# A change to a kernel

A Trainium2 kernel in raw Bass for eight cores. Each change is traced through the code before it is run; then its result is given, and at the end why.

## The inputs

From the reference program:

~~~python
kernel_name = 'mk_xattn_seq_d4_seqx_r4_b9c2e9'
~~~

The reference program's inputs, by name, type and shape, before any split over the cores:

~~~text
x: float32 [8, 256, 256]
ctx_768: float32 [8, 77, 192]
mask_BxS2_if1: int32 [8, 77]
L0_xattn_ln1_g: float32 [256]
L0_xattn_ln1_b: float32 [256]
L0_xattn_ln2_g: float32 [256]
L0_xattn_ln2_b: float32 [256]
L0_xattn_ln3_g: float32 [256]
L0_xattn_ln3_b: float32 [256]
L0_xattn_sa_wq: float32 [256, 1024]
L0_xattn_sa_wk: float32 [256, 1024]
L0_xattn_sa_wv: float32 [256, 1024]
L0_xattn_sa_wo: float32 [1024, 256]
L0_xattn_sa_bo: float32 [256]
L0_xattn_ca_wq: float32 [256, 1024]
L0_xattn_ca_wk: float32 [192, 1024]
L0_xattn_ca_wv: float32 [192, 1024]
L0_xattn_ca_wo: float32 [1024, 256]
L0_xattn_ca_bo: float32 [256]
L0_xattn_ff_w1: float32 [256, 2048]
L0_xattn_ff_b1: float32 [2048]
L0_xattn_ff_w2: float32 [1024, 256]
L0_xattn_ff_b2: float32 [256]
L1_xattn_wq1: float32 [1024, 256]
L1_xattn_wk1: float32 [1024, 256]
L1_xattn_wv1: float32 [1024, 256]
L1_xattn_wo1: float32 [256, 1024]
L1_xattn_bo1: float32 [256]
L1_xattn_wq2: float32 [1024, 256]
L1_xattn_wk2: float32 [1024, 192]
L1_xattn_wv2: float32 [1024, 192]
L1_xattn_wo2: float32 [256, 1024]
L1_xattn_bo2: float32 [256]
L1_xattn_w_geglu: float32 [2048, 256]
L1_xattn_b_geglu: float32 [2048]
L1_xattn_w_ffout: float32 [256, 1024]
L1_xattn_b_ffout: float32 [256]
L1_xattn_ln1_g: float32 [256]
L1_xattn_ln1_b: float32 [256]
L1_xattn_ln2_g: float32 [256]
L1_xattn_ln2_b: float32 [256]
L1_xattn_ln3_g: float32 [256]
L1_xattn_ln3_b: float32 [256]
L2_xattn_Wq: float32 [256, 2048]
L2_xattn_Wk: float32 [192, 2048]
L2_xattn_Wv: float32 [192, 2048]
L2_xattn_Wo: float32 [2048, 256]
L2_xattn_gamma: float32 [256]
L2_xattn_beta: float32 [256]
L3_xattn_ln1_g: float32 [256]
L3_xattn_ln1_b: float32 [256]
L3_xattn_ln2_g: float32 [256]
L3_xattn_ln2_b: float32 [256]
L3_xattn_ln3_g: float32 [256]
L3_xattn_ln3_b: float32 [256]
L3_xattn_Wq1: float32 [256, 1024]
L3_xattn_Wk1: float32 [256, 1024]
L3_xattn_Wv1: float32 [256, 1024]
L3_xattn_Wo1: float32 [1024, 256]
L3_xattn_bo1: float32 [256]
L3_xattn_Wq2: float32 [256, 1024]
L3_xattn_Wk2: float32 [192, 1024]
L3_xattn_Wv2: float32 [192, 1024]
L3_xattn_Wo2: float32 [1024, 256]
L3_xattn_bo2: float32 [256]
L3_xattn_Wff1: float32 [256, 2048]
L3_xattn_bff1: float32 [2048]
L3_xattn_Wff2: float32 [1024, 256]
L3_xattn_bff2: float32 [256]
~~~

## The kernel

This version passes the check below. Parts that the changes do not touch are left out, as marked.

~~~python
import numpy as np
import concourse.bass as bass
from concourse import mybir
F32 = mybir.dt.float32
F32R = mybir.dt.float32r
I32 = mybir.dt.int32
ALU = mybir.AluOpType
ACT = mybir.ActivationFunctionType
AX = mybir.AxisListType
P = 128
NCORES = 8
SEQ, DM = 256, 256
NKEY, DCTX = 77, 192
KEYP = NKEY + 1
HEADS, DH = 16, 64
DATT = HEADS * DH
SCALE = DH ** -0.5
PAIRS = HEADS // 2
DFF = 4 * DM
FFT = DFF // P
MHEADS, MDH = 8, 256
MPAIRS = MHEADS // 2
MSCALE = MDH ** -0.5
JT = SEQ // P
KT = DM // P
CROWS, CT = 96, DCTX // 96
CHUNK = 1024
NSLOT = 12
NSTAGE = 5
NWHOLE = 6
EPS = 1e-5
MASKED = 2.0 ** 127
BLOCKS = 3
PHASES = [("self", 0), ("cross", 0), ("ff", 0), ("self", 1), ("cross", 1), ("ff", 1), ("masked", 0),
          ("self", 2), ("cross", 2), ("ff", 2)]
MASKED_PHASE = 6
WARM_PRODUCTS = 5
IDLE_PRODUCTS = {8: 13, 9: 13}
EARLY_CONTEXT = MASKED_PHASE + 2
FOLD_AFTER = {1: 0, 2: 1, 4: 2, 5: 3}
FOLD_NAMES = ("MK", "MQ", "MV", "MO")
CHUNKS_OF = {
    "self": ["QK0", "V0", "QK1", "V1", "O0", "QK2", "QK3", "O1"],
    "cross": ["Q0", "O0", "Q1", "O1"],
    "ff": ["GA0", "GA1", "D0", "GA2", "GA3", "D1"],
    "masked": [],
}
CONTEXT = ["K0", "V0", "K1", "V1"]
SPLIT_NAMES = [(_g, _n) for _g, (_kind, _) in enumerate(PHASES) for _n in CHUNKS_OF[_kind]]
WHOLE_NAMES = []
# ... lines 51 to 55 left out
WHOLE_AFTER = {11: 1, 12: 1, 13: 1, 14: 1, 15: 1, 16: 1, 20: 1, 22: 2, 23: 1, 25: 1, 26: 3, 31: 4, 39: 3, 40: 1, 44: 3, 48: 3}
STREAM = []
# ... lines 58 to 61 left out
INDEX = {key: i for i, key in enumerate(STREAM)}
NCHUNKS = len(STREAM)
WHOLE = [INDEX[key] for key in WHOLE_NAMES]
SPLIT = [INDEX[key] for key in SPLIT_NAMES]
NTH = {i: n for part in (WHOLE, SPLIT) for n, i in enumerate(part)}
BY_VECTOR = SPLIT[0:3]
BY_POOL = SPLIT[3:]
BY_SCALAR = SPLIT[0:5]
SPLIT_BY = [13, 20, 25, 35, 40, 45, 48, 54, 54, 54]
def rows_of(i):
    g, name = STREAM[i]
    return CROWS if name[:2] in ("MK", "MV") or (PHASES[g][0] == "cross" and name[0] in "KV") else P
def build(nc, x_in, w_in, ctx_in, mask_in, ln_in, ffb_in, bias_in, mln_in, out):
    def sem(name):
        return nc.alloc_semaphore(name)
    def sb(name, shape, dtype=F32):
        return nc.alloc_sbuf_tensor(name, shape, dtype)
    def ps(name):
        return nc.alloc_psum_tensor(name, [P, 512], F32)
    X = sb("X", [P, JT, DM])
    W = sb("W", [P, NSLOT, 2, CHUNK], F32R)
# ... lines 83 to 98 left out
    qkh, qkl = sb("qkh", [P, 2, 512], F32R), sb("qkl", [P, 2, 512], F32R)
    qkT = sb("qkT", [P, 2, 512])
    V = sb("V", [P, JT, HEADS, DH])
# ... lines 102 to 106 left out
    sums, rsum = sb("sums", [P, 2, 4]), sb("rsum", [P, 2, 4])
    oTh, oTl = sb("oTh", [P, 2, SEQ], F32R), sb("oTl", [P, 2, SEQ], F32R)
    ctx = sb("ctx", [CROWS, CT, KEYP])
    maskint = sb("maskint", [1, NKEY], I32)
    mask32 = sb("mask32", [1, 2, KEYP])
    maskrow = sb("maskrow", [1, 2, KEYP], F32R)
    ones32, ones = sb("ones32", [1, P]), sb("ones", [1, P], F32R)
    warm = sb("warm", [P, 2])
    bankS = [ps("S0"), ps("S1")]
    bankT = [ps("T0"), ps("T1")]
    bankQ, bankO, bankM, bankA = ps("Q"), ps("O_ps"), ps("M"), ps("A")
    accum = bankA[:, :].rearrange("p (j d) -> p j d", j=JT)
    scorebank = [bankS[0], bankS[1], bankQ, bankO]
    headbank = [bankS[0], bankS[1], bankM]
    foldbank = {"cross": [bankS[0], bankT[0], bankS[0], bankS[1]], "ff": [bankO, bankQ, bankS[0], bankA],
                "last": [bankO, bankQ, bankT[0], bankA]}
    valuebank = [bankT[0], bankT[1], bankO, bankA]
    gatebank, upbank = [bankT[0], bankT[1], bankQ], [bankS[0], bankS[1], bankM]
    maskedbank = [bankM, bankT[1]]
    keybank = [bankQ, bankO]
    qkbank = [bankQ, bankM]
    x_loaded = [sem("x_loaded0"), sem("x_loaded1")]
    ln_loaded, ctx_loaded, ffb_loaded, mask_loaded, mln_loaded = [
        sem(n) for n in ("ln_loaded", "ctx_loaded", "ffb_loaded", "mask_loaded", "mln_loaded")]
    consts_made, mask_ready, warm_made = sem("consts_made"), sem("mask_ready"), sem("warm_made")
# ... lines 132 to 140 left out
    x_done, xb_done = sem("x_done"), sem("xb_done")
# ... lines 142 to 146 left out
    fold_ready, fold_done = sem("fold_ready"), sem("fold_done")
    S = {}
# ... lines 149 to 156 left out
        S[kind] = {n: sem(f"{kind}_{n}") for n in names.split()}
    went_on = {nc.gpsimd.engine: sem("pool_went_on"), nc.vector.engine: sem("dve_went_on")}
    def after(eng, semaphore, count):
        if count > 0:
            eng.wait_ge(semaphore, count)
    def hold(eng, semaphore, count):
        eng.wait_ge(semaphore, count)
        eng.sem_inc(went_on[eng.engine], 1)
    def norms(g):
        return sum(PHASES[i][0] != "masked" for i in range(g + 1))
# ... lines 167 to 179 left out
    def split_of(i):
        return (vector_split, 2 * BY_VECTOR.index(i) + 2) if i in BY_VECTOR else (pool_split, BY_POOL.index(i) + 1)
    def high(i):
        return W[0:rows_of(i), NTH[i] % NSLOT, 0, :]
    def low(i):
        return W[0:rows_of(i), NTH[i] % NSLOT, 1, :]
    def staged(i):
        return stage[0:rows_of(i), NTH[i] % NSTAGE, :]
    def stage_arrival(i):
        return stage_loaded[NTH[i] % NSTAGE], 16 * (NTH[i] // NSTAGE + 1)
    def whole(i):
        return W32[0:rows_of(i), NTH[i] % NWHOLE, :]
    def arrive(pe, g, name):
        i = INDEX[g, name]
        if i in WHOLE:
            pe.wait_ge(whole_loaded[NTH[i] % NWHOLE], 16 * (NTH[i] // NWHOLE + 1))
        else:
            pe.wait_ge(*split_of(i))
    def w_tile(g, name, lo, n):
        i = INDEX[g, name]
        return high(i)[:, lo:lo + n], low(i)[:, lo:lo + n]
    def whole_tile(g, name, lo, n):
        return whole(INDEX[g, name])[:, lo:lo + n]
    def product(o, lhs, rhs, start, stop, **kw):
        nc.tensor.matmul(o, lhs[0], rhs[0], start=start, stop=False, **kw)
        nc.tensor.matmul(o, lhs[0], rhs[1], start=False, stop=False, **kw)
        return nc.tensor.matmul(o, lhs[1], rhs[0], start=False, stop=stop, **kw)
    def product_early(pe, terms, late, high_there, low_there, starts=(0,), between=lambda: None):
        low_passes = []
        for n, (o, lhs, rhs, _) in enumerate(terms):
            if n < len(high_there):
                pe.wait_ge(*high_there[n])
            nc.tensor.matmul(o, lhs[0], rhs[0], start=(n in starts), stop=False, skip_group_check=True)
            nc.tensor.matmul(o, *((lhs[1], rhs[0]) if late else (lhs[0], rhs[1])), start=False, stop=False,
                             skip_group_check=True)
        between()
        for n, (o, lhs, rhs, last) in enumerate(terms):
            if n < len(low_there):
                pe.wait_ge(*low_there[n])
            low_passes.append(nc.tensor.matmul(o, *((lhs[0], rhs[1]) if late else (lhs[1], rhs[0])), start=False,
                                               stop=last, skip_group_check=True))
        return low_passes
    hT = [(hTh[:, k, :], hTl[:, k, :]) for k in range(KT)]
    def hT_there(g):
        return [[(hTh_by_act, norms(g)), (hTh_by_dve, norms(g))],
                [(hT_ready, KT * (norms(g) - 1) + k + 1) for k in range(KT)]]
    def hT_tokens(j):
        return [(hTh[:, k, j * P:(j + 1) * P], hTl[:, k, j * P:(j + 1) * P]) for k in range(KT)]
    def turnbank(g):
        return {"self": (bankM, bankS[1]), "cross": (bankT[0], bankT[1]), "ff": (bankM, bankQ),
                "masked": (bankM, bankT[1])}[PHASES[g][0]]
    def pe_turn_x(pe, g):
        masked = PHASES[g][0] == "masked"
        for _ in range(IDLE_PRODUCTS.get(g, 0)):
            nc.tensor.matmul(bankM[:, 0:P], ident[:, :], ident[:, :], start=True, stop=True)
        source = X if masked else xhat
        for k in range(KT):
            for j in range(JT):
                if k == 0:
                    if masked:
                        pe.wait_ge(x_done, JT * (g - 1) + j + 1)
                    else:
                        pe.wait_ge((xhat_ready, xhat_by_act)[j], norms(g))
                if k == 1 and g + 1 == EARLY_CONTEXT:
                    pe.wait_ge(S["cross"]["v_copied"], 2 * PHASES[EARLY_CONTEXT][1] + 1)
                t = nc.tensor.transpose(turnbank(g)[k][:, j * P:(j + 1) * P], source[:, j, k * P:(k + 1) * P],
                                        ident[:, :])
                if j == JT - 1:
                    t.then_inc(xT_ready, 1)
    def weigh_pair(pe, s, p, bank, heads, keys, values, there, at=0):
        for k, v in enumerate(values):
            for hh in range(2):
                if k == 0 and hh < len(there):
                    pe.wait_ge(*there[hh])
                m = nc.tensor.matmul(bank[hh * DH:(hh + 1) * DH, at:at + SEQ], v[:, 2 * p + hh, :],
                                     probT[0:keys, heads[hh][0], heads[hh][1] + k * SEQ:heads[hh][1] + (k + 1) * SEQ],
                                     start=(k == 0), stop=(k == len(values) - 1), skip_group_check=True)
        m.then_inc(s["o_ready"], 1)
    def o_project(pe, s, g, r, p):
        if p % 4 == 0:
            arrive(pe, g, f"O{p // 4}")
        if p == 0:
            after(pe, x_done, JT * g)
        rhs = w_tile(g, f"O{p // 4}", (p % 4) * DM, DM)
        terms = [(accum[:, j, :], [o[:, p % 2, j * P:(j + 1) * P] for o in (oTh, oTl)], rhs, p == PAIRS - 1)
                 for j in range(JT)]
        product_early(pe, terms, 0, [(s["o_high"], PAIRS * r + p + 1)], [(s["o_split"], PAIRS * r + p + 1)],
                      starts=(0,) if p == 0 else ())[-1].then_inc(s["o_step"], 1)
    def pe_self(pe, g):
        s, r = S["self"], PHASES[g][1]
        def qk(p):
            if p % 2 == 0 and INDEX[g, f"QK{p // 2}"] != BY_SCALAR[0]:
                arrive(pe, g, f"QK{p // 2}")
            if p > 0:
                pe.wait_ge(s["qk_split"], PAIRS * r + p)
            if p == 0:
                after(pe, fold_done, folded_before(g) - 1)
                if g + 1 == EARLY_CONTEXT:
                    pe.wait_ge(S["cross"]["k_copied"], 2 * r + 1)
            terms = [(bankQ[:, half * SEQ:(half + 1) * SEQ],
                      w_tile(g, f"QK{p // 2}", half * 512 + k * 256 + (p % 2) * P, P), hT[k], k == KT - 1)
                     for k in range(KT) for half in range(2)]
            if p == 0 and g == 0:
                for n, (q, h) in enumerate(((0, 0), (0, 1), (1, 0))):
                    for k in range(KT):
                        for half in range(2):
                            o, lhs, rhs, _ = terms[2 * k + half]
                            if n == 0 and k == 0:
                                pe.wait_ge(scalar_high, half + 1)
                            if n < 2 and half == 0:
                                pe.wait_ge(*hT_there(g)[n][k])
                            if n == 2 and k == 0:
                                pe.wait_ge(vector_split, half + 1)
                            m = nc.tensor.matmul(o, lhs[q], rhs[h], start=(n == 0 and k == 0 and half == 0),
                                                 stop=(n == 2 and k == KT - 1), skip_group_check=True)
                m.then_inc(s["qk_ready"], 1)
                return
            there = [[signal for signal in part for half in range(2)] for part in hT_there(g)] if p == 0 else ((), ())
            product_early(pe, terms, 1, *there)[-1].then_inc(s["qk_ready"], 1)
        def values(n):
            half, j = n // 2, n % 2
            if n == 0 and g == 0:
                pe.wait_ge(scalar_high, 2 * BY_SCALAR.index(INDEX[g, "V0"]) + 2)
                w = [w_tile(g, "V0", k * 512, 512) for k in range(KT)]
                for m, (h, q) in enumerate(((0, 0), (1, 0), (0, 1))):
                    for j in range(JT):
                        for k in range(KT):
                            if m == 2 and j == 0 and k == 0:
                                arrive(pe, g, "V0")
                            v = nc.tensor.matmul(valuebank[j][:, :], hT_tokens(j)[k][h], w[k][q], start=(m == 0 and k == 0),
                                                 stop=(m == 2 and k == KT - 1), skip_group_check=True)
                        if m == 2:
                            v.then_inc(s["v_ready"], 1)
                return
            if n == 1 and g == 0:
                return
            if j == 0:
                arrive(pe, g, f"V{half}")
            if n == 2 and g + 1 == EARLY_CONTEXT:
                pe.wait_ge(S["cross"]["k_copied"], 2 * r + 2)
            if n == 3:
                after(pe, fold_done, folded_before(g))
            for k in range(KT):
                m = product(valuebank[n][:, :], hT_tokens(j)[k], w_tile(g, f"V{half}", k * 512, 512),
                            start=(k == 0), stop=(k == KT - 1))
            m.then_inc(s["v_ready"], 1)
        def scores(p):
            pe.wait_ge(s["qk_high"], PAIRS * r + p + 1)
            if p == 0:
                after(pe, fold_done, folded_before(g))
                if g + 1 == EARLY_CONTEXT:
                    pe.wait_ge(S["cross"]["v_copied"], 2 * r + 2)
            else:
                pe.wait_ge(s["p_norm"], HEADS * r + 2 * p - 1)
            u = p % 2
            halves_ = [slice(0, DH), slice(DH, 2 * DH)]
            for n, (q, k) in enumerate(((qkh, qkh), (qkl, qkh), (qkh, qkl))):
                if n == 1:
                    pe.wait_ge(s["qk_split"], PAIRS * r + p + 1)
                for j in range(JT):
                    for hh, i in enumerate(halves_):
                        m = nc.tensor.matmul(headbank[(2 * p + hh) % 3][:, j * SEQ:(j + 1) * SEQ],
                                             q[i, u, j * P:(j + 1) * P], k[i, u, SEQ:2 * SEQ],
                                             start=(n == 0 and j == 0), stop=(n == 2), skip_group_check=True)
            m.then_inc(s["s_ready"], 1)
        def turn(h):
            pe.wait_ge(s["p_norm"], HEADS * r + h + 1)
            if h < 2:
                pe.wait_ge(s[("v_by_act", "v_by_dve")[h]], 2 * r + 1)
            else:
                pe.wait_ge(s[("pT_by_act", "pT_by_dve")[h % 2]], PAIRS * r + h // 2)
            for k in range(JT):
                for j in range(JT):
                    t = nc.tensor.transpose(bankT[h % 2][:, k * SEQ + j * P:k * SEQ + (j + 1) * P],
                                            prob[:, h % 2, j * SEQ + k * P:j * SEQ + (k + 1) * P],
                                            ident[:, :])
            t.then_inc(s["pT_ready"], 1)
        def weigh(p):
            after(pe, s["o_split"], PAIRS * r + p)
            if p == 0:
                pe.wait_ge(s["v_by_act"], 2 * r + 2)
                pe.wait_ge(s["v_by_dve"], 2 * r + 2)
            there = [(s[n], PAIRS * r + p + 1) for n in ("pT_by_act", "pT_by_dve")]
            weigh_pair(pe, s, p, bankO, [(0, 0), (1, 0)], P, [V[:, j, :, :] for j in range(JT)], there)
# ... lines 364 to 369 left out
        values(3)
        for p in range(PAIRS):
            if p + 1 < PAIRS:
                scores(p + 1)
            turn(2 * p)
            if p == PAIRS - 1:
                o_project(pe, s, g, r, PAIRS - 3)
            turn(2 * p + 1)
            if p + 2 < PAIRS:
                qk(p + 2)
            elif p + 2 == PAIRS and g + 1 != EARLY_CONTEXT:
                cross_keys(pe, g + 1, 0)
            if p >= 1 and p != PAIRS - 2:
                o_project(pe, s, g, r, p - 1)
            weigh(p)
        if g + 1 != EARLY_CONTEXT:
            cross_values(pe, g + 1, 0, (0,))
        o_project(pe, s, g, r, PAIRS - 1)
        if g + 1 != EARLY_CONTEXT:
            cross_values(pe, g + 1, 0, (1, 2, 3))
            cross_keys(pe, g + 1, 1)
        if g + 1 in FOLD_AFTER:
            fold_unit(pe, g + 1, 0, (0,))
        pe_turn_x(pe, g + 1)
        if g + 1 in FOLD_AFTER:
            fold_unit(pe, g + 1, 0, (1,))
    def cross_keys(pe, g, half):
        s, r = S["cross"], PHASES[g][1]
        arrive(pe, g, f"K{half}")
        if r == 0 and half == 0:
            pe.wait_ge(ctx_loaded, 16)
            pe.wait_ge(ctx_padded, 1)
        for i in range(4):
            for c in range(CT):
                m = nc.tensor.matmul(keybank[half][:, i * KEYP:(i + 1) * KEYP],
                                     whole_tile(g, f"K{half}", c * 512 + i * P, P), ctx[:, c, :],
                                     start=(c == 0), stop=(c == CT - 1))
        m.then_inc(s["k_ready"], 1)
    def cross_valuebank(g, half):
        return bankS[1] if half == 0 else bankS[0] if g == EARLY_CONTEXT else bankA
    def cross_values(pe, g, half, quarters=range(4)):
        s, r = S["cross"], PHASES[g][1]
        if 0 in quarters:
            arrive(pe, g, f"V{half}")
        for q in quarters:
            n, c = q // CT * SEQ, q % CT
            m = nc.tensor.matmul(cross_valuebank(g, half)[0:NKEY, n:n + SEQ], ctx[:, c, 0:NKEY],
                                 whole_tile(g, f"V{half}", c * 512 + n, SEQ), start=(c == 0), stop=(c == CT - 1))
        if 3 in quarters:
            m.then_inc(s["v_ready"], 1)
    def pe_cross(pe, g):
        s, r = S["cross"], PHASES[g][1]
        def query(p):
            if p % 4 == 0:
                arrive(pe, g, f"Q{p // 4}")
            after(pe, s["q_copied"], PAIRS * r + p - 1)
            terms = [(query_bank(p), w_tile(g, f"Q{p // 4}", k * 512 + (p % 4) * P, P), hT[k], k == KT - 1)
                     for k in range(KT)]
            low = product_early(pe, terms, 1, *(hT_there(g) if p == 0 else ((), ())))
            low[-1].then_inc(s["q_ready"], 1)
        def scores(p):
            if p in (0, PAIRS // 2):
                pe.wait_ge(s["k_copied"], 2 * r + 1 + p // (PAIRS // 2))
            if p >= 2:
                pe.wait_ge(s["p_norm"], PAIRS * r + p - 1)
            if p == 0 and g in FOLD_AFTER:
                pe.wait_ge(fold_done, folded_before(g) + 1)
            if p == 1:
                pe.wait_ge(s["v_copied"], 2 * r + 1)
            u = p % 2
            pe.wait_ge(s["q_copied"], PAIRS * r + p + 1)
            for j in range(JT):
                m = nc.tensor.matmul(bankS[u][:, j * 2 * KEYP:(j + 1) * 2 * KEYP], qkT[:, u, j * P:(j + 1) * P],
                                     kT[:, p, :, :].rearrange("p e c -> p (e c)"), start=True, stop=True)
            m.then_inc(s["s_ready"], 1)
        def turn(p):
            pe.wait_ge(s["p_norm"], PAIRS * r + p + 1)
            if p >= 2:
                pe.wait_ge(s["pT_copied"], PAIRS * r + p - 1)
            turn_quad(p % 2, bankT[p % 2]).then_inc(s["pT_ready"], 1)
        def weigh(p):
            after(pe, s["o_split"], PAIRS * r + p - p % 2)
            if p == 0:
                pe.wait_ge(s["v_copied"], 2 * r + 2)
                pe.wait_ge(s["k_copied"], 2 * r + 2)
            weigh_pair(pe, s, p, bankM if p == PAIRS - 1 else bankO, [(p % 2, 0), (p % 2, SEQ)], NKEY, [Vc[:, :, :]],
                       [(s["pT_copied"], PAIRS * r + p + 1)], 0 if p == PAIRS - 1 else p % 2 * SEQ)
        query(0)
        query(1)
        scores(0)
        query(2)
        scores(1)
        if g != EARLY_CONTEXT:
            pe.wait_ge(x_done, JT * g)
            cross_values(pe, g, 1)
        query(3)
        for a in range(0, PAIRS, 2):
            for p in (a, a + 1):
                if p + 2 < PAIRS:
                    scores(p + 2)
                turn(p)
# ... lines 471 to 484 left out
        pe_fold(pe, g)
    def query_bank(p):
        return qkbank[p % 2][:, 0:SEQ]
    def turn_quad(u, bank):
        for j in range(JT):
            for hh in range(2):
                i, o = 2 * j + hh, quad_of(j, hh)
                t = nc.tensor.transpose(bank[0:NKEY, o * P:(o + 1) * P], prob[:, u, i * NKEY:(i + 1) * NKEY], ident[:, :])
        return t
    def folded_before(g):
        return MPAIRS * sum(i < g for i in FOLD_AFTER)
    def fold_bank(g, u):
        return foldbank["last" if g + 1 == MASKED_PHASE else PHASES[g][0]][u]
    def fold_unit(pe, g, u, parts=(0, 1)):
# ... lines 499 to 502 left out
        bank = fold_bank(g, u)
        if bank is bankA:
            pe.wait_ge(x_done, JT * (g + 1))
        if stage_ > 0 and stage_ != 2:
            pe.wait_ge(fold_done, MPAIRS * (stage_ - 1) + u + 1)
        if stage_ in (0, 2):
            for i in range(4):
# ... lines 510 to 529 left out
    def pe_fold(pe, g):
        ahead = MPAIRS - 2 if g + 1 == MASKED_PHASE else MPAIRS - 1
        if g in FOLD_AFTER:
            for u in range(1, ahead):
                fold_unit(pe, g, u)
        if g + 1 < len(PHASES):
            pe_turn_x(pe, g + 1)
        if g in FOLD_AFTER:
            for u in range(ahead, MPAIRS):
                fold_unit(pe, g, u)
    def pe_ff(pe, g):
        s, r = S["ff"], PHASES[g][1]
        def up(i):
            if i % 2 == 0:
                arrive(pe, g, f"GA{i // 2}")
            after(pe, s["f_split"], FFT * r + i - 2)
            if i < 2:
                after(pe, fold_done, folded_before(g) - 1 + i)
            terms = [(bank[i % 3][:, 0:SEQ], w_tile(g, f"GA{i // 2}", half * 512 + k * 256 + (i % 2) * P, P), hT[k],
                      k == KT - 1) for half, bank in enumerate((gatebank, upbank)) for k in range(KT)]
            if i == 0:
                there = [[signal for signal in part for half in range(2)] for part in hT_there(g)]
                low = product_early(pe, [terms[half * KT + k] for k in range(KT) for half in range(2)], 1, *there,
                                    starts=(0, 1))
                low[-2].then_inc(s["g_ready"], 1)
            else:
                low = product_early(pe, terms[:KT], 1, (), ()) + product_early(pe, terms[KT:], 1, (), ())
                low[KT - 1].then_inc(s["g_ready"], 1)
            low[-1].then_inc(s["a_ready"], 1)
        def down(i):
            if i % 4 == 0:
                arrive(pe, g, f"D{i // 4}")
            if i == 0:
                after(pe, x_done, JT * g)
            rhs = w_tile(g, f"D{i // 4}", (i % 4) * DM, DM)
            terms = [(accum[:, j, :], [f[:, i % 2, j * P:(j + 1) * P] for f in (qkh, qkl)], rhs, i == FFT - 1)
                     for j in range(JT)]
            product_early(pe, terms, 0, [(s["f_high"], FFT * r + i + 1)], [(s["f_split"], FFT * r + i + 1)],
                          starts=(0,) if i == 0 else ())[-1].then_inc(s["f_step"], 1)
        up(0)
        up(1)
        for i in range(2, FFT):
            up(i)
            down(i - 2)
        if g in FOLD_AFTER:
            fold_unit(pe, g, 0)
        down(FFT - 2)
        down(FFT - 1)
        pe_fold(pe, g)
    def pe_masked(pe, g):
        s = S["masked"]
        def scores(u):
            if u == 0:
                pe.wait_ge(fold_done, MPAIRS * 2)
            for j in range(JT):
                o = scorebank[u][:, j * 2 * KEYP:(j + 1) * 2 * KEYP]
                for k in range(KT):
                    if u == 0 and j == 0:
                        pe.wait_ge((xT_by_act, xT_by_dve)[k], 1)
                    m = nc.tensor.matmul(o, xT[:, k, j * P:(j + 1) * P],
                                         mkT[:, 4 * u + 2 * k:4 * u + 2 * k + 2, :].rearrange("p i c -> p (i c)"),
                                         start=False, stop=(k == KT - 1), skip_group_check=True)
            m.then_inc(s["s_ready"], 1)
        def turn(u):
            pe.wait_ge(s["p_norm"], u + 1)
            if u == 1:
                pe.wait_ge(xT_by_dve, 1)
            after(pe, s["pT_copied"], u - 1)
            turn_quad(u % 2, maskedbank[u % 2]).then_inc(s["pT_ready"], 1)
        def weigh(u):
            if u == 0:
                pe.wait_ge(fold_done, MPAIRS * 4)
            pe.wait_ge(s["pT_copied"], u + 1)
            for j in range(JT):
                for hh in range(2):
                    i = quad_of(j, hh)
                    m = nc.tensor.matmul(accum[:, j, :], probT[0:NKEY, u % 2, i * P:(i + 1) * P],
                                         mv_[0:NKEY, (2 * u + hh) * MDH:(2 * u + hh + 1) * MDH],
                                         start=(u == 0 and j == 0 and hh == 0), stop=(u == MPAIRS - 1 and hh == 1),
                                         skip_group_check=True)
            m.then_inc(s["o_step"], 1)
        def mask(u):
            if u == 0:
                pe.wait_ge(mask_ready, 3)
            if u == 2:
                pe.wait_ge(fold_done, MPAIRS * 3 + 2)
            for j in range(JT):
                nc.tensor.matmul(scorebank[u][:, j * 2 * KEYP:(j + 1) * 2 * KEYP], ones[:, :],
                                 maskrow[:, :, :].rearrange("p e c -> p (e c)"), start=(j == 0), stop=False,
                                 skip_group_check=True)
        for u in range(MPAIRS):
            mask(u)
        scores(0)
        scores(1)
        scores(2)
        for u in range(MPAIRS):
            turn(u)
            if u + 3 < MPAIRS:
                scores(u + 3)
            if u >= 1:
                weigh(u - 1)
        weigh(MPAIRS - 1)
        cross_keys(pe, EARLY_CONTEXT, 0)
        cross_values(pe, EARLY_CONTEXT, 0)
        cross_keys(pe, EARLY_CONTEXT, 1)
        cross_values(pe, EARLY_CONTEXT, 1, (0, 1))
        pe_turn_x(pe, g + 1)
        cross_values(pe, EARLY_CONTEXT, 1, (2, 3))
    def copy(o, i):
        return nc.scalar.activation(o, i, ACT.Copy)
    def act_split(act, i, halves_=range(2)):
        for half in halves_:
            if half == 0:
                act.wait_ge(*stage_arrival(i))
            part = slice(half * CHUNK // 2, (half + 1) * CHUNK // 2)
            copy(high(i)[:, part], staged(i)[:, part]).then_inc(scalar_high, 1)
    def act_xhat(act, g):
        act.wait_ge(xhat_centred, norms(g))
        act.wait_ge(rstd_ready, g + 1)
        nc.scalar.activation(xhat[:, 1, :], xhat[:, 1, :], ACT.Copy, scale=rstd[:, 1:2]).then_inc(xhat_by_act, 1)
    def act_hT_high(act, g):
        n = norms(g)
        act.wait_ge(xT_ready, KT * g + 1)
        gain, offset = gain_of(g, 0)
        nc.scalar.activation(hTh[:, 0, :], turnbank(g)[0][:, 0:SEQ], ACT.Identity, scale=gain, bias=offset)\
            .then_inc(hTh_by_act, 1)
        act.wait_ge(hTh_by_dve, n)
        gain, offset = gain_of(g, 1)
        nc.scalar.activation(turnbank(g)[1][:, 0:SEQ], turnbank(g)[1][:, 0:SEQ], ACT.Identity, scale=gain, bias=offset)\
            .then_inc(hT32_by_act, 1)
    def act_x_copy(act, g):
        act.wait_ge(xT_ready, KT * g + 1)
        copy(xT[:, 0, :], turnbank(g)[0][:, 0:SEQ]).then_inc(xT_by_act, 1)
    def act_o_high(act, s, r, p, bank=bankO):
        act.wait_ge(s["o_ready"], PAIRS * r + p + 1)
        after(act, s["o_step"], PAIRS * r + p - 1)
        copy(oTh[:, p % 2, :], bank[:, 0:SEQ]).then_inc(s["o_high"], 1)
    def act_bias(act, g):
        n = norms(g) + 1
        if PHASES[g][0] != "masked" and n < norms(len(PHASES) - 1):
            after(act, xb_done, n - 1)
            act.dma_start(bias[:, n % 2, :], bias_in[n:n + 1, :].partition_broadcast(P)).then_inc(bias_loaded[n % 2], 16)
    def act_k_copy(act, r, half):
        s = S["cross"]
        if half == 0:
            act.wait_ge(keys_zeroed, 1)
        act.wait_ge(s["k_ready"], 2 * r + half + 1)
        for e in range(2):
            i = copy(*key_columns(half, e))
        i.then_inc(s["k_copied"], 1)
    def act_cross_v(act, g, half):
        s, r = S["cross"], PHASES[g][1]
        act.wait_ge(s["v_ready"], 2 * r + half + 1)
        copy(Vc[:, 8 * half:8 * half + 8, :], bank_pairs(cross_valuebank(g, half), NKEY)).then_inc(s["v_copied"], 1)
    def act_self(act, g):
        s, r = S["self"], PHASES[g][1]
        c = S["cross"]
        def qk_high(p):
            act.wait_ge(s["qk_ready"], PAIRS * r + p + 1)
            after(act, s["s_ready"], PAIRS * r + p - 1)
            nc.scalar.activation(qkh[:, p % 2, 0:SEQ], bankQ[:, 0:SEQ], ACT.Copy, scale=SCALE)
            copy(qkh[:, p % 2, SEQ:512], bankQ[:, SEQ:512]).then_inc(s["qk_high"], 1)
        def v_copy(n):
            half, j = n // 2, n % 2
            act.wait_ge(s["v_ready"], 4 * r + n + 1)
            copy(value_columns(P, j, half), bank_pairs(valuebank[n], P)).then_inc(s["v_by_act"], 1)
        def exps(h):
            act.wait_ge(s["max_ready"], HEADS * r + h + 1)
            u, hh = h // 2 % 2, h % 2
            bank = headbank[h % 3]
            for j in range(JT):
                e = nc.scalar.activation(bank[:, j * SEQ:(j + 1) * SEQ],
                                         bank[:, j * SEQ:(j + 1) * SEQ], ACT.Exp,
                                         bias=negmax[:, hh, j:j + 1], accum_out=sums[:, u, 2 * hh + j:2 * hh + j + 1])
            e.then_inc(s["exp_done"], 1)
        def pT_copy(h):
            act.wait_ge(s["pT_ready"], HEADS * r + h + 1)
            after(act, s["o_ready"], PAIRS * r + h // 2)
            copy(probT[:, h % 2, :], bankT[h % 2][:, :]).then_inc(s["pT_by_act"], 1)
        qk_high(0)
        if g == 0:
# ... lines 711 to 740 left out
    def value_columns(keys, j, half):
        return V[0:keys, j, 8 * half:8 * half + 8, :]
    def bank_pairs(bank, keys):
        return bank[0:keys, :].rearrange("p (i d) -> p i d", i=8)
    def key_columns(half, e):
        rows_ = slice(e * DH, (e + 1) * DH)
        return (kT[rows_, half * 4:(half + 1) * 4, e, :],
                keybank[half][rows_, 0:4 * KEYP].rearrange("p (i c) -> p i c", i=4))
    def act_cross(act, g):
        s, r = S["cross"], PHASES[g][1]
        def q_copy(p):
            act.wait_ge(s["q_ready"], PAIRS * r + p + 1)
            after(act, s["s_ready"], PAIRS * r + p - 1)
            nc.scalar.activation(qkT[:, p % 2, 0:SEQ], query_bank(p), ACT.Copy, scale=SCALE)\
                .then_inc(s["q_copied"], 1)
        def exps(p):
            act.wait_ge(s["max_ready"], PAIRS * r + p + 1)
            for j in range(JT):
                e = exp_tiles(p % 2, bankS[p % 2], j)
            e.then_inc(s["exp_done"], 1)
        def group_high(a):
            act.wait_ge(s["o_ready"], PAIRS * r + a + 2)
            after(act, s["o_step"], PAIRS * r + a)
            copy(oTh[:, :, :].rearrange("p u t -> p (u t)"), bankO[:, :]).then_inc(s["o_high"], 2)
        q_copy(0)
        q_copy(1)
# ... lines 767 to 781 left out
        def last_high():
            act_o_high(act, s, r, PAIRS - 2)
            act_o_high(act, s, r, PAIRS - 1, bankM)
        act_fold(act, g, last_high, ACT.Gelu)
        act_bias(act, g)
    def exp_tiles(u, bank, j):
        for hh in range(2):
            i = 2 * j + hh
            scores = bank[:, i * KEYP:i * KEYP + NKEY]
            e = nc.scalar.activation(scores, scores, ACT.Exp, bias=negmax[:, u, i:i + 1], accum_out=sums[:, u, i:i + 1])
        return e
    def quad_of(j, hh):
        return 2 * hh + j
    def act_fold_copy(act, g, u):
        stage_ = FOLD_AFTER[g]
        act.wait_ge(fold_ready, MPAIRS * stage_ + u + 1)
        source = fold_bank(g, u)
        if stage_ == 3:
            i = copy(mv_[:, 512 * u:512 * (u + 1)], source[0:KEYP, :])
        else:
            i = nc.scalar.activation((mkT if stage_ == 1 else foldT)[:, 4 * u:4 * u + 4, :],
                                     source[:, 0:4 * KEYP].rearrange("p (i c) -> p i c", i=4), ACT.Copy,
                                     scale=MSCALE if stage_ == 1 else 1.0)
        i.then_inc(fold_done, 1)
    def act_fold(act, g, before_last=lambda: None, table=None):
        def load_table():
            if table is not None:
                nc.scalar.activation(warm[:, 1:2], warm[:, 0:1], table)
        def fold_copy(u):
            act_fold_copy(act, g, u)
# ... lines 812 to 826 left out
    def act_ff(act, g):
# ... lines 828 to 830 left out
        def gelu(i):
            act.wait_ge(s["g_ready"], FFT * r + i + 1)
            after(act, s["f_ready"], FFT * r + i - 1)
            nc.scalar.activation(prob[:, i % 2, 0:SEQ], gatebank[i % 3][:, 0:SEQ], ACT.Gelu,
                                 bias=ffb[:, r, FFT + i:FFT + i + 1]).then_inc(s["gelu_done"], 1)
        def f_high(i):
            act.wait_ge(s["f_ready"], FFT * r + i + 1)
            after(act, s["f_step"], FFT * r + i - 1)
            copy(qkh[:, i % 2, 0:SEQ], upbank[i % 3][:, 0:SEQ]).then_inc(s["f_high"], 1)
        for i in range(FFT):
            gelu(i)
# ... lines 842 to 846 left out
        def exps(u):
            act.wait_ge(s["max_ready"], u + 1)
            for j in range(JT):
                e = exp_tiles(u % 2, scorebank[u], j)
            e.then_inc(s["exp_done"], 1)
# ... lines 852 to 859 left out
    def minus(o, a, high_):
        return nc.vector.tensor_tensor(o, a, high_.bitcast(F32), ALU.subtract)
    def dve_split(dve, i, halves_=range(2)):
        for half in halves_:
            dve.wait_ge(scalar_high, 2 * BY_SCALAR.index(i) + half + 1)
            part = slice(half * CHUNK // 2, (half + 1) * CHUNK // 2)
            minus(low(i)[:, part], staged(i)[:, part], high(i)[:, part]).then_inc(vector_split, 1)
    def dve_stats(dve, n, written):
        for j in range(JT):
            hold(dve, *written(j))
            nc.vector.bn_stats(bnst[:, j, 0:6], X[:, j, :]).then_inc(bn_ready, 1)
        for j in range(JT):
            hold(dve, bn_ready, JT * n + j + 1)
            nc.vector.bn_aggr(mv[:, j, :], bnst[:, j, :]).then_inc(ln_stats, 1)
        dve.wait_ge(ln_stats, JT * (n + 1))
    def dve_xhat(dve, g):
        nc.vector.tensor_scalar(xhat[:, 1, :], X[:, 1, :], mv[:, 1, 0:1], None, ALU.subtract).then_inc(xhat_centred, 1)
        dve.wait_ge(rstd_ready, g + 1)
        nc.vector.tensor_scalar(xhat[:, 0, :], X[:, 0, :], mv[:, 0, 0:1], rstd[:, 0:1],
                                ALU.subtract, ALU.mult).then_inc(xhat_ready, 1)
    def gain_of(g, k):
        kind, blk = PHASES[g]
        row = blk * 3 + ("self", "cross", "ff").index(kind)
        return lnT[:, 0, row, k:k + 1], lnT[:, 1, row, k:k + 1]
    def gain_of(g, k):
        kind, blk = PHASES[g]
        row = blk * 3 + ("self", "cross", "ff").index(kind)
        return lnT[:, 0, row, k:k + 1], lnT[:, 1, row, k:k + 1]
    def dve_hT_low(dve, g):
        n = norms(g)
        first, second = [bank[:, 0:SEQ] for bank in turnbank(g)]
        dve.wait_ge(xT_ready, KT * (g + 1))
        nc.vector.tensor_scalar(hTh[:, 1, :], second, *gain_of(g, 1), ALU.mult, ALU.add).then_inc(hTh_by_dve, 1)
        dve.wait_ge(hTh_by_act, n)
        nc.vector.tensor_scalar(first, first, *gain_of(g, 0), ALU.mult, ALU.add).then_inc(hT32_by_dve, 1)
        hold(dve, hT32_by_dve, n)
        minus(hTl[:, 0, :], first, hTh[:, 0, :]).then_inc(hT_ready, 1)
        dve.wait_ge(hT32_by_act, n)
        minus(hTl[:, 1, :], second, hTh[:, 1, :]).then_inc(hT_ready, 1)
    def dve_norm_into(dve, g):
        if PHASES[g][0] == "masked":
            dve.wait_ge(xT_ready, KT * (g + 1))
            nc.vector.tensor_copy(xT[:, 1, :], turnbank(g)[1][:, 0:SEQ]).then_inc(xT_by_dve, 1)
        else:
            dve_stats(dve, g, lambda j: (x_done, JT * (g - 1) + j + 1))
            dve_xhat(dve, g)
            dve_hT_low(dve, g)
    def dve_mask(dve):
        dve.wait_ge(mask_loaded, 16)
        dve.wait_ge(consts_made, 2)
        for e in range(2):
            i = nc.vector.tensor_scalar(mask32[:, e, 0:NKEY], maskint[:, :], 0.0, 1.0, ALU.not_equal, ALU.subtract)
        i.then_inc(mask_ready, 1)
        dve.wait_ge(mask_ready, 1)
        nc.vector.tensor_scalar(maskrow[:, :, :], mask32[:, :, :], MASKED, None, ALU.mult).then_inc(mask_ready, 1)
        nc.vector.tensor_copy(ones[:, :], ones32[:, :]).then_inc(mask_ready, 1)
    def dve_o_low(dve, s, r, p, bank=bankO):
        dve.wait_ge(s["o_high"], PAIRS * r + p + 1)
        minus(oTl[:, p % 2, :], bank[:, 0:SEQ], oTh[:, p % 2, :]).then_inc(s["o_split"], 1)
    def dve_residual(dve, g, step, count):
        dve.wait_ge(step, count)
        dve.wait_ge(xb_done, norms(g))
        for j in range(JT):
            nc.vector.tensor_tensor(X[:, j, :], accum[:, j, :], X[:, j, :], ALU.add).then_inc(x_done, 1)
    def dve_self(dve, g):
        s, r = S["self"], PHASES[g][1]
        c = S["cross"]
        def maxima(h):
            dve.wait_ge(s["s_ready"], PAIRS * r + h // 2 + 1)
            nc.vector.tensor_reduce(negmax[:, h % 2, 0:JT], headbank[h % 3][:, :].rearrange("p (j k) -> p j k", j=JT),
                                    AX.X, ALU.max, negate=True).then_inc(s["max_ready"], 1)
        def v_copy(n):
            half, j = n // 2, n % 2
            dve.wait_ge(s["v_ready"], 4 * r + n + 1)
            nc.vector.tensor_copy(value_columns(P, j, half), bank_pairs(valuebank[n], P)).then_inc(s["v_by_dve"], 1)
        def normalise(h):
            u, at = h // 2 % 2, slice(2 * (h % 2), 2 * (h % 2) + 2)
            dve.wait_ge(s["exp_done"], HEADS * r + h + 1)
            nc.vector.reciprocal(rsum[:, u, at], sums[:, u, at]).then_inc(s["sum_inv"], 1)
            dve.wait_ge(s["sum_inv"], HEADS * r + h + 1)
            after(dve, s["pT_ready"], HEADS * r + h - 1)
            nc.vector.tensor_tensor(prob[:, h % 2, :].rearrange("p (j k) -> p j k", j=JT),
                                    headbank[h % 3][:, :].rearrange("p (j k) -> p j k", j=JT),
                                    rsum[:, u, at].unsqueeze(2).broadcast_to([P, JT, SEQ]), ALU.mult)\
                .then_inc(s["p_norm"], 1)
        def pT_copy(h):
            dve.wait_ge(s["pT_ready"], HEADS * r + h + 1)
            after(dve, s["o_ready"], PAIRS * r + h // 2)
            nc.vector.tensor_copy(probT[:, h % 2, :], bankT[h % 2][:, :]).then_inc(s["pT_by_dve"], 1)
        def qk_low(p):
            dve.wait_ge(s["qk_high"], PAIRS * r + p + 1)
            nc.vector.scalar_tensor_tensor(qkl[:, p % 2, 0:SEQ], bankQ[:, 0:SEQ], SCALE, qkh[:, p % 2, 0:SEQ].bitcast(F32),
                                           ALU.mult, ALU.subtract)
            minus(qkl[:, p % 2, SEQ:512], bankQ[:, SEQ:512], qkh[:, p % 2, SEQ:512]).then_inc(s["qk_split"], 1)
        qk_low(0)
        if g == 0:
            dve_split(dve, BY_VECTOR[2])
        v_copy(1)
        maxima(0)
        maxima(1)
        qk_low(1)
        normalise(0)
        v_copy(3)
        for p in range(PAIRS):
            normalise(2 * p + 1)
            if p > 0:
                dve_o_low(dve, s, r, p - 1)
            if p + 1 < PAIRS:
                maxima(2 * p + 2)
                maxima(2 * p + 3)
            pT_copy(2 * p + 1)
            if p + 1 < PAIRS:
                normalise(2 * p + 2)
            if p + 2 < PAIRS:
                qk_low(p + 2)
        dve_o_low(dve, s, r, PAIRS - 1)
        dve_residual(dve, g, s["o_step"], PAIRS * (r + 1))
        dve_stats(dve, g + 1, lambda j: (x_done, JT * g + j + 1))
        dve_xhat(dve, g + 1)
        dve_hT_low(dve, g + 1)
    def quad(u):
        return prob[:, u, 0:4 * NKEY].rearrange("p (i k) -> p i k", i=4)
    def bank_quad(bank):
        return bank[:, 0:4 * KEYP].rearrange("p (i k) -> p i k", i=4)[:, :, 0:NKEY]
    def dve_cross(dve, g):
        s, r = S["cross"], PHASES[g][1]
        def maxima(p):
            dve.wait_ge(s["s_ready"], PAIRS * r + p + 1)
            nc.vector.tensor_reduce(negmax[:, p % 2, :], bank_quad(bankS[p % 2]), AX.X, ALU.max, negate=True)\
                .then_inc(s["max_ready"], 1)
        def pT_copy(p):
            after(dve, s["o_ready"], PAIRS * r + p - 1)
            pT_copy_quad(dve, s, PAIRS * r, p, bankT[p % 2])
        def normalise(p):
            after(dve, s["pT_ready"], PAIRS * r + p - 1)
            normalise_quad(dve, s, PAIRS * r, p, bankS[p % 2])
        def group_low(a):
            dve.wait_ge(s["o_high"], PAIRS * r + a + 2)
            minus(oTl[:, :, :].rearrange("p u t -> p (u t)"), bankO[:, :], oTh[:, :, :].rearrange("p u t -> p (u t)"))                .then_inc(s["o_split"], 2)
        maxima(0)
        maxima(1)
# ... lines 1001 to 1018 left out
    def normalise_quad(dve, s, done, p, bank):
        dve.wait_ge(s["exp_done"], done + p + 1)
        nc.vector.reciprocal(rsum[:, p % 2, :], sums[:, p % 2, :]).then_inc(s["sum_inv"], 1)
        dve.wait_ge(s["sum_inv"], done + p + 1)
        nc.vector.tensor_tensor(quad(p % 2), bank_quad(bank), rsum[:, p % 2, :].unsqueeze(2).broadcast_to([P, 4, NKEY]),
                                ALU.mult).then_inc(s["p_norm"], 1)
    def pT_copy_quad(dve, s, done, p, bank):
        dve.wait_ge(s["pT_ready"], done + p + 1)
        nc.vector.tensor_copy(probT[0:NKEY, p % 2, :], bank[0:NKEY, :]).then_inc(s["pT_copied"], 1)
    def dve_ff(dve, g):
        s, r = S["ff"], PHASES[g][1]
        def gate(i):
            dve.wait_ge(s["a_ready"], FFT * r + i + 1)
            dve.wait_ge(s["gelu_done"], FFT * r + i + 1)
            a = upbank[i % 3][:, 0:SEQ]
            nc.vector.scalar_tensor_tensor(a, a, ffb[:, r, i:i + 1], prob[:, i % 2, 0:SEQ], ALU.add, ALU.mult)\
                .then_inc(s["f_ready"], 1)
        def f_low(i):
            dve.wait_ge(s["f_high"], FFT * r + i + 1)
            minus(qkl[:, i % 2, 0:SEQ], upbank[i % 3][:, 0:SEQ], qkh[:, i % 2, 0:SEQ]).then_inc(s["f_split"], 1)
        for i in range(FFT):
            gate(i)
# ... lines 1041 to 1044 left out
    def dve_masked(dve, g):
        s = S["masked"]
        def maxima(u):
            dve.wait_ge(s["s_ready"], u + 1)
            if u >= 2:
                dve.wait_ge(s["exp_done"], u - 1)
            nc.vector.tensor_reduce(negmax[:, u % 2, :], bank_quad(scorebank[u]), AX.X, ALU.max, negate=True)\
                .then_inc(s["max_ready"], 1)
        def normalise(u):
            after(dve, s["pT_ready"], u - 1)
            normalise_quad(dve, s, 0, u, scorebank[u])
        def pT_copy(u):
            after(dve, s["o_step"], u - 1)
            pT_copy_quad(dve, s, 0, u, maskedbank[u % 2])
# ... lines 1059 to 1063 left out
        for u in range(MPAIRS):
# ... lines 1065 to 1067 left out
            if u + 2 < MPAIRS:
                normalise(u + 2)
        dve.wait_ge(s["o_step"], MPAIRS)
        for j in range(JT):
            nc.vector.tensor_tensor(X[:, j, :], accum[:, j, :], X[:, j, :], ALU.add).then_inc(s["r_ready"], 1)
        dve_stats(dve, g, lambda j: (s["r_ready"], j + 1))
        dve.wait_ge(mln_loaded, 32)
# ... lines 1075 to 1079 left out
        for j in range(JT):
            dve.wait_ge(s["y_ready"], j + 1)
            nc.vector.scalar_tensor_tensor(X[:, j, :], X[:, j, :], rstd[:, j:j + 1], mln[:, 1, :], ALU.mult, ALU.add)\
                .then_inc(x_done, 1)
        dve_stats(dve, g + 1, lambda j: (x_done, JT * g + j + 1))
        dve_xhat(dve, g + 1)
        dve_hT_low(dve, g + 1)
    def pool_rsqrt(pool, g):
        hold(pool, ln_stats, JT * (g + 1))
        nc.gpsimd.tensor_tensor(rstd[:, :], mv[:, :, 1], halves[:, :], ALU.pow).then_inc(rstd_ready, 1)
    def pool_bias(pool, g):
        n = norms(g) - 1
        hold(pool, xhat_ready, n + 1)
        hold(pool, bias_loaded[n % 2], 16 * (n // 2 + 1))
        nc.gpsimd.tensor_tensor(X[:, :, :], X[:, :, :], bias[:, n % 2:n % 2 + 1, :].broadcast_to([P, JT, DM]), ALU.add)\
            .then_inc(xb_done, 1)
    def pool_stream(pool, g, chunks, between):
        if PHASES[g][0] != "masked":
            hold(pool, xhat_ready, norms(g))
        for n, i in enumerate(chunks):
# ... lines 1100 to 1103 left out
            else:
# ... lines 1105 to 1108 left out
                hold(pool, pool_high, NTH[i] - len(BY_SCALAR) + 1)
            nc.gpsimd.tensor_tensor(low(i), staged(i), high(i).bitcast(F32), ALU.subtract).then_inc(pool_split, 1)
        if len(chunks) <= 2:
            between()
    def pool_between(pool, g):
        kind = PHASES[g][0]
        if kind != "masked":
            pool_bias(pool, g)
    PE = {"self": pe_self, "cross": pe_cross, "ff": pe_ff, "masked": pe_masked}
    ACTE = {"self": act_self, "cross": act_cross, "ff": act_ff, "masked": act_masked}
    DVE = {"self": dve_self, "cross": dve_cross, "ff": dve_ff, "masked": dve_masked}
# ... lines 1120 to 1196 left out
        def _(pe):
            pe.wait_ge(warm_made, 2)
            for _ in range(WARM_PRODUCTS):
                nc.tensor.matmul(bankM[:, 0:SEQ], prob[:, 0, 0:P], prob[:, 0, 0:SEQ], start=True, stop=True)
            pe.wait_ge(consts_made, 3)
            pe_turn_x(pe, 0)
            for _ in range(WARM_PRODUCTS):
                nc.tensor.matmul(bankS[0][:, 0:P], ident[:, :], ident[:, :], start=True, stop=True)
            for g, (kind, _) in enumerate(PHASES):
                PE[kind](pe, g)
def side_by_side(parts):
    c = np.concatenate(parts, axis=1)
    return np.concatenate([c, c[:P - len(c)]]) if len(c) < P else c
def chunks_of_phase(kind, w):
    def cols(m, rows, lo, n):
        return [m[k:k + rows, lo:lo + n] for k in range(0, len(m), rows)]
    def tall(m, n):
        return side_by_side([m[P * (4 * n + i):P * (4 * n + i + 1)] for i in range(4)])
# ... lines 1215 to 1239 left out
def kernel(**inputs):
# ... lines 1241 to 1272 left out
    args = [nc.dram_tensor(n, per_core[0][n].shape, mybir.dt.from_np(per_core[0][n].dtype), kind="ExternalInput").ap()
            for n in order]
    out = nc.dram_tensor("out", (SEQ, DM), F32, kind="ExternalOutput").ap()
# ... lines 1276 to 1279 left out
~~~

## The check

Each version is built for the chip and then run in the instruction-level simulator with its race detector on. The run must end, and the outputs must be finite and agree with the reference within bounds. A version can fail by a data race, a semaphore race, a deadlock, NaN or inf, wrong values, a read of memory that it has not written, or a refusal by the build. The simulator fills memory that was never written with NaN and refuses most reads of bytes that still belong to an earlier tile.

## Change 1, to the kernel above

~~~diff
--- before.py
+++ after.py
@@ -35,7 +35,7 @@
           ("self", 2), ("cross", 2), ("ff", 2)]
 MASKED_PHASE = 6
 WARM_PRODUCTS = 5
-IDLE_PRODUCTS = {8: 13, 9: 13}
+IDLE_PRODUCTS = {8: 17, 9: 17}
 EARLY_CONTEXT = MASKED_PHASE + 2
 FOLD_AFTER = {1: 0, 2: 1, 4: 2, 5: 3}
 FOLD_NAMES = ("MK", "MQ", "MV", "MO")
@@ -116,6 +116,8 @@
     bankT = [ps("T0"), ps("T1")]
     bankQ, bankO, bankM, bankA = ps("Q"), ps("O_ps"), ps("M"), ps("A")
     accum = bankA[:, :].rearrange("p (j d) -> p j d", j=JT)
+    def down_sum(g, j):
+        return bankO[:, 0:DM] if g == len(PHASES) - 1 and j == 1 else accum[:, j, :]
     scorebank = [bankS[0], bankS[1], bankQ, bankO]
     headbank = [bankS[0], bankS[1], bankM]
     foldbank = {"cross": [bankS[0], bankT[0], bankS[0], bankS[1]], "ff": [bankO, bankQ, bankS[0], bankA],
@@ -240,8 +242,6 @@
                         pe.wait_ge(x_done, JT * (g - 1) + j + 1)
                     else:
                         pe.wait_ge((xhat_ready, xhat_by_act)[j], norms(g))
-                if k == 1 and g + 1 == EARLY_CONTEXT:
-                    pe.wait_ge(S["cross"]["v_copied"], 2 * PHASES[EARLY_CONTEXT][1] + 1)
                 t = nc.tensor.transpose(turnbank(g)[k][:, j * P:(j + 1) * P], source[:, j, k * P:(k + 1) * P],
                                         ident[:, :])
                 if j == JT - 1:
@@ -298,6 +298,8 @@
             product_early(pe, terms, 1, *there)[-1].then_inc(s["qk_ready"], 1)
         def values(n):
             half, j = n // 2, n % 2
+            if n == 0 and g + 1 == EARLY_CONTEXT:
+                pe.wait_ge(S["cross"]["v_copied"], 2 * r + 1)
             if n == 0 and g == 0:
                 pe.wait_ge(scalar_high, 2 * BY_SCALAR.index(INDEX[g, "V0"]) + 2)
                 w = [w_tile(g, "V0", k * 512, 512) for k in range(KT)]
@@ -379,8 +381,10 @@
                 qk(p + 2)
             elif p + 2 == PAIRS and g + 1 != EARLY_CONTEXT:
                 cross_keys(pe, g + 1, 0)
-            if p >= 1 and p != PAIRS - 2:
+            if p >= 1 and p < PAIRS - 3 or p == PAIRS - 1:
                 o_project(pe, s, g, r, p - 1)
+            elif p == (PAIRS - 2 if g + 1 == EARLY_CONTEXT else PAIRS - 3):
+                o_project(pe, s, g, r, PAIRS - 4)
             weigh(p)
         if g + 1 != EARLY_CONTEXT:
             cross_values(pe, g + 1, 0, (0,))
@@ -406,7 +410,9 @@
                                      start=(c == 0), stop=(c == CT - 1))
         m.then_inc(s["k_ready"], 1)
     def cross_valuebank(g, half):
-        return bankS[1] if half == 0 else bankS[0] if g == EARLY_CONTEXT else bankA
+        if g == EARLY_CONTEXT:
+            return (bankT[0], bankS[0])[half]
+        return (bankS[1], bankA)[half]
     def cross_values(pe, g, half, quarters=range(4)):
         s, r = S["cross"], PHASES[g][1]
         if 0 in quarters:
@@ -425,8 +431,15 @@
             after(pe, s["q_copied"], PAIRS * r + p - 1)
             terms = [(query_bank(p), w_tile(g, f"Q{p // 4}", k * 512 + (p % 4) * P, P), hT[k], k == KT - 1)
                      for k in range(KT)]
-            low = product_early(pe, terms, 1, *(hT_there(g) if p == 0 else ((), ())))
-            low[-1].then_inc(s["q_ready"], 1)
+            product_early(pe, terms, 1, (), ())[-1].then_inc(s["q_ready"], 1)
+        def first_queries():
+            arrive(pe, g, "Q0")
+            after(pe, s["q_copied"], PAIRS * r)
+            terms = [(query_bank(p), w_tile(g, "Q0", k * 512 + p * P, P), hT[k], k == KT - 1)
+                     for p in range(2) for k in range(KT)]
+            low = product_early(pe, terms, 1, *hT_there(g), starts=(0, KT))
+            for p in range(2):
+                low[KT * p + KT - 1].then_inc(s["q_ready"], 1)
         def scores(p):
             if p in (0, PAIRS // 2):
                 pe.wait_ge(s["k_copied"], 2 * r + 1 + p // (PAIRS // 2))
@@ -454,8 +467,7 @@
                 pe.wait_ge(s["k_copied"], 2 * r + 2)
             weigh_pair(pe, s, p, bankM if p == PAIRS - 1 else bankO, [(p % 2, 0), (p % 2, SEQ)], NKEY, [Vc[:, :, :]],
                        [(s["pT_copied"], PAIRS * r + p + 1)], 0 if p == PAIRS - 1 else p % 2 * SEQ)
-        query(0)
-        query(1)
+        first_queries()
         scores(0)
         query(2)
         scores(1)
@@ -562,10 +574,15 @@
             if i == 0:
                 after(pe, x_done, JT * g)
             rhs = w_tile(g, f"D{i // 4}", (i % 4) * DM, DM)
-            terms = [(accum[:, j, :], [f[:, i % 2, j * P:(j + 1) * P] for f in (qkh, qkl)], rhs, i == FFT - 1)
+            terms = [(down_sum(g, j), [f[:, i % 2, j * P:(j + 1) * P] for f in (qkh, qkl)], rhs, i == FFT - 1)
                      for j in range(JT)]
-            product_early(pe, terms, 0, [(s["f_high"], FFT * r + i + 1)], [(s["f_split"], FFT * r + i + 1)],
-                          starts=(0,) if i == 0 else ())[-1].then_inc(s["f_step"], 1)
+            there = (s["f_high"], FFT * r + i + 1), (s["f_split"], FFT * r + i + 1)
+            if (g, i) == (len(PHASES) - 1, FFT - 1):
+                for j in range(JT):
+                    product_early(pe, terms[j:j + 1], 0, there[0:1], there[1:2], starts=())[-1].then_inc(s["f_step"], 1)
+                return
+            product_early(pe, terms, 0, there[0:1], there[1:2],
+                          starts=() if i > 0 else (0, 1) if g == len(PHASES) - 1 else (0,))[-1].then_inc(s["f_step"], 1)
         up(0)
         up(1)
         for i in range(2, FFT):
@@ -622,6 +639,8 @@
         scores(0)
         scores(1)
         scores(2)
+        pe.wait_ge(fold_done, MPAIRS * 3 + 3)
+        cross_values(pe, EARLY_CONTEXT, 0, (0,))
         for u in range(MPAIRS):
             turn(u)
             if u + 3 < MPAIRS:
@@ -630,7 +649,7 @@
                 weigh(u - 1)
         weigh(MPAIRS - 1)
         cross_keys(pe, EARLY_CONTEXT, 0)
-        cross_values(pe, EARLY_CONTEXT, 0)
+        cross_values(pe, EARLY_CONTEXT, 0, (1, 2, 3))
         cross_keys(pe, EARLY_CONTEXT, 1)
         cross_values(pe, EARLY_CONTEXT, 1, (0, 1))
         pe_turn_x(pe, g + 1)
@@ -920,7 +939,9 @@
         dve.wait_ge(step, count)
         dve.wait_ge(xb_done, norms(g))
         for j in range(JT):
-            nc.vector.tensor_tensor(X[:, j, :], accum[:, j, :], X[:, j, :], ALU.add).then_inc(x_done, 1)
+            if j == 1 and g == len(PHASES) - 1:
+                dve.wait_ge(step, count + 1)
+            nc.vector.tensor_tensor(X[:, j, :], down_sum(g, j), X[:, j, :], ALU.add).then_inc(x_done, 1)
     def dve_self(dve, g):
         s, r = S["self"], PHASES[g][1]
         c = S["cross"]
~~~

### Trace

Step 1. The hunks, in order.
- `IDLE_PRODUCTS`: 13 to 17 filler matmuls into bankM, phases 8 and 9.
- `down_sum(g, j)`: bankO[:, 0:256] for g=9, j=1; otherwise the accum half in bankA.
- `pe_turn_x`: loses the `v_copied` wait before k=1 at g=7.
- `values(0)`: gains a `v_copied` wait at g=7.
- The `o_project` placement in `pe_self`.
- `cross_valuebank`: early half 0 goes from bankS[1] to bankT[0]; half 1 stays bankS[0].
- `query(0)` and `query(1)` become `first_queries()`, on bankQ and bankM.
- `down`: uses down_sum; the last trip of g=9 is split with two `f_step` increments.
- `pe_masked`: a `fold_done` wait and quarter 0 of V0 before the turn loop; (1, 2, 3) remain later.
- `dve_residual`: reads down_sum, with an extra wait at g=9, j=1.

Step 2. Idle products. At g=8 they write bankM at the end of self phase 7. The last head on bankM is h=14 (14 % 3 = 2), and `turn(14)` has already waited for `p_norm` of that head. At g=9 they sit in `pe_turn_x(pe, 9)`, called by `pe_fold` at the end of cross 8. Part of the code just before that is left out, but only the count of products differs from the passing kernel, and the first product stands in the same place.

Step 3. Is bankT[0] free when V0 quarter 0 is written in the masked phase? `foldbank["last"]` is [bankO, bankQ, bankT[0], bankA], so unit 2 of the phase 5 fold used it. `act_fold_copy` reads it and increments `fold_done`. Stage 3 units complete at 13, 14, 15 and 16. The new line waits `MPAIRS * 3 + 3` = 15, which is unit 2. The copy order by u agrees with `mask(2)` waiting 14 for bankQ (unit 1). Gate products of phase 5 on bankT[0] were consumed before the fold. The masked phase itself turns in bankM and bankT[1], scores in S0, S1, Q and O, and sums in A. Nothing else touches bankT[0], so the data of quarter 0 stays.

Step 4. Does the bank's accumulation survive the gap? Quarter 0 is n=0, c=0 with start; quarter 1 is n=0, c=1 with stop; quarters 2 and 3 are n=256. The Trainium skill says `first_mm` clears bits of the bank and not data, so quarter 2's start comes after columns 0:256 are finished. Matmuls between go to other banks. `v_ready` still increments only in quarter 3.

Step 5. Can the earlier waits deadlock? `fold_done` 15 needs ACT to copy unit 2, whose products PE issued in `pe_fold(5)` before the masked phase. ACT's order is partly left out. Even if it ran exps 0 to 2 first, their scores and masks are issued before the new wait, and the maxima and exps of those units need no turn. Only exps(3) would depend on a later `scores(3)`. `arrive` for V0 now comes before turn(0). WHOLE_AFTER sums to 28, and its last entry 48:3 puts V0 among the last three loads. If those follow split load 48, its staging slot 3 was held by chunk 43, which Pool splits in phase 5 (SPLIT_BY 40 to 45). The loading code is left out, but no printed line ties it to the masked turns.

Step 6. Who may overwrite bankT[0] afterwards? Phase 7's `pe_turn_x` uses bankM and bankS[1]. The first writer is `values(0)` through `valuebank[0]`, and it now waits `v_copied` ≥ 2·2+1 = 5, which is half 0 of block 2. ACT must make that copy before phase 7's hT: in the old code `pe_turn_x(7)` waited for 5 at k=1, ahead of the second `xT_ready`, and the ACT order printed is unchanged. So no cycle forms.

Step 7. What did the removed wait guard? `turnbank(7)[1]` is bankS[1], formerly V0's home. Now its last use is masked score unit 1, read by exps(1) and normalise(1). `turn(1)` waits `p_norm` ≥ 2, so those reads are complete. Later, `scores(0)` still waits `v_copied` 6 before S0 and S1.

Step 8. Projection order. For g other than 7: p=1..4 give 0..3, p=5 gives 4, p=7 gives 5 and 6, then 7; this equals the old order. For g=7, projection 4 moves to p=6. weigh(5) needs o_split of pair 4, and act_o_high(4) needs o_step 3: available. weigh(6) needs o_low(5), whose o_high needs o_step 4, i.e. projection 3: available. o_high(6) overwrites slot 0 only at o_step 5, which is projection 4, issued before weigh(6). No stall and no early overwrite.

Step 9. `first_queries`. There are four terms: (p0,k0), (p0,k1), (p1,k0), (p1,k1); starts are (0, 2), one per bank. High waits cover n=0 and 1, which are hT k=0 and k=1; terms 2 and 3 reuse the same hT. Low waits likewise. Low indices 1 and 3 carry the `q_ready` increments, at each bank's stop. `q_copied` ≥ 8r equals the stronger of the two old waits. Does bankM come too early, before hT_ready? Its last reader in the self phase is normalise(14), closed by turn(14). bankQ is first written after the same `hTh_by_act` wait as before.

Step 10. The split down at g=9. down(0) waits x_done 18, so the phase 8 residual is done, and with it the o_low reads of bankO and the ACT reads before them. ff banks are T0, T1, Q, S0, S1, M and A; phase 9 has no fold. Starts (0, 1) open bankA and bankO separately, and `starts=()` follows. f_step reaches 16+7 = 23 after i=6, 24 after j=0 of i=7, and 25 after j=1. The call to `dve_residual` is left out; FFT·3 = 24 fits the old count. At 24 it reads bankA while PE writes bankO, a different bank. j=1 waits 25. Matmuls finish in program order, so each count has one meaning. f_high waits reach only 22. The DVE add takes one PSUM input, which is legal.

Step 11. Weighing. No fault follows from the printed lines. The riskiest new access is V0's quarter 0 into bankT[0] ahead of the masked loop, closed by `pe.wait_ge(fold_done, MPAIRS * 3 + 3)` before it and the `v_copied` wait in `values(0)` after it. The residue of doubt lies in the unseen ACT and load ordering. The forecast is a pass.

Verdict before the run: it passes the check (chance of passing: 88 in 100).

### Result

The version passed the check. It also gave the right result on a Trainium2 chip.

## Why change 1 passed

A near version failed with a data race:

~~~text
PsumBankConflict: PSUM bank conflict (core 0): PE WRITE(T0) and the earlier Activation READ(T0) both use PSUM bank 2, partitions 0-31, and nothing orders them: the earlier instruction is Activation instruction #322 and engine PE is only synchronized with Activation instructions through #321.
Prior Instruction I-1253 : ACT Activation wait:S[fold_ready]>=15 out=[dt.float32@V_set+1024:[[2048, 78], [1, 512]]] in=[dt.float32@T0_set:[[512, 78], [1, 512]], 0, 1, 0] func=ActivationFunctionType.Copy  update:S[fold_done]++1
[cut]
~~~

From that version to this one:

~~~diff
--- before.py
+++ after.py
@@ -640,4 +640,5 @@
         scores(1)
         scores(2)
+        pe.wait_ge(fold_done, MPAIRS * 3 + 3)
         cross_values(pe, EARLY_CONTEXT, 0, (0,))
         for u in range(MPAIRS):
~~~

The easiest place to break was the early `cross_values(pe, EARLY_CONTEXT, 0, (0,))`. `cross_valuebank` now puts the early V0 in `bankT[0]`, which is also unit 2 of `foldbank["last"]`, and quarter 0 moves ahead of the turn loop. ACT empties that unit with the stage 3 copy in `act_fold_copy`. That copy waits `fold_ready` for 4·3+2+1 = 15 and raises `fold_done` to 15.

The earlier PE waits before that point reach only 14, `MPAIRS * 3 + 2` in `mask(2)`, which is unit 1's copy. The near version lacked only `pe.wait_ge(fold_done, MPAIRS * 3 + 3)`. Its message names exactly this gap: PE WRITE(T0) against Activation READ(T0) by I-1253, whose wait is `S[fold_ready]>=15`, with PE synchronized through #321 and not #322. `weigh(0)` waits for 16, but inside the loop, after the write. In the kernel before the change all of V0 came after `weigh(MPAIRS - 1)` and went to `bankS[1]`.

After V0's own quarters 1 to 3, the next writer of the bank is `values(0)` of phase 7, held by `v_copied` ≥ 2·2+1 = 5.

The deciding rule is in the message: two engines on one bank and its partitions need an order. The Trainium skill's PSUM page says the same per bank and quadrant, and that the chip does not arbitrate. The near version on a chip: not run.

The trace in hindsight. The forecast was right. Step 3 decided it: it found that unit 2 of the last fold shares `bankT[0]` and that 15 is its count; step 6 closed the later end with `v_copied` 5. Recounted: 28 whole loads, `fold_done` 15, `v_copied` 5 and 6, `f_step` 23, 24 and 25, the projection order for both kinds of self phase. Step 5 rested on left-out lines for the load order and ACT's order in the masked phase, and step 10 on the unseen call of `dve_residual`; the pass settles these for the simulator, and the right result on the chip agrees.

To carry over. When a matmul is moved earlier and into another PSUM bank, find the last reader of that bank on another engine and compare its semaphore count with the highest count the issuing engine has already waited for; a wait one unit short leaves the bank open unless something else orders the two.
